# A change to a kernel

A Trainium2 kernel in raw Bass. Each change is traced through the code before it is run; then its result is given, and at the end why.

## The inputs

From the reference program:

~~~python
kernel_name = 'mk_sandwich_d1_jaxref_r8_9905da'
_drawn_inputs = setup_inputs
def setup_inputs(seed: int=0):
    np.random.seed(seed)
    _w = jnp.asarray
    def _L0_attn_setup():
        import jax, jax.numpy as jnp
        import numpy as np
        B, N, D = (8, 256, 128)
        key = jax.random.key(seed)
        k1, k2, k3, k4 = jax.random.split(key, 4)
        data = jax.random.normal(k1, (B, N, D), dtype=jnp.float32)
        W1 = jax.random.normal(k2, (1, D), dtype=jnp.float32) * 0.02
        b1 = jnp.zeros((D,), dtype=jnp.float32)
        W2 = jax.random.normal(k3, (2 * D, D), dtype=jnp.float32) * 0.02
        return {'data': data, 'W1': W1, 'b1': b1, 'W2': W2}
    _L0_attn_in = _L0_attn_setup()
    def _L0_ffn_setup():
        import jax, jax.numpy as jnp
        import numpy as np
        D_IN, D_HID = (128, 512)
        def _ternary(key, shape):
            return jax.random.randint(key, shape, -1, 2).astype(jnp.float32)
        def _tlin(x, w, s):
            return jnp.einsum('bsi,oi->bso', x, w) * s
        key = jax.random.key(seed)
        ks = jax.random.split(key, 12)
        inv = lambda fan: 1.0 / np.sqrt(fan).astype(np.float32)
        return {'x': jax.random.normal(ks[0], (4, 256, D_IN), dtype=jnp.float32), 'w1_w': _ternary(ks[1], (D_HID, D_IN)), 'w1_s': jax.random.uniform(ks[2], (D_HID,), dtype=jnp.float32) * inv(D_IN), 'w2_w': _ternary(ks[3], (D_HID, D_IN)), 'w2_s': jax.random.uniform(ks[4], (D_HID,), dtype=jnp.float32) * inv(D_IN), 'h1_w': _ternary(ks[5], (D_HID, D_HID)), 'h1_s': jax.random.uniform(ks[6], (D_HID,), dtype=jnp.float32) * inv(D_HID), 'h2_w': _ternary(ks[7], (D_HID, D_HID)), 'h2_s': jax.random.uniform(ks[8], (D_HID,), dtype=jnp.float32) * inv(D_HID), 'w3_w': _ternary(ks[9], (D_IN, D_HID)), 'w3_s': jax.random.uniform(ks[10], (D_IN,), dtype=jnp.float32) * inv(D_HID)}
    _L0_ffn_in = _L0_ffn_setup()
    _d = {'L0_attn_data': _L0_attn_in['data'], 'L0_attn_W1': _L0_attn_in['W1'], 'L0_attn_b1': _L0_attn_in['b1'], 'L0_attn_W2': _L0_attn_in['W2'], 'L0_ffn_w1_w': _L0_ffn_in['w1_w'], 'L0_ffn_w1_s': _L0_ffn_in['w1_s'], 'L0_ffn_w2_w': _L0_ffn_in['w2_w'], 'L0_ffn_w2_s': _L0_ffn_in['w2_s'], 'L0_ffn_h1_w': _L0_ffn_in['h1_w'], 'L0_ffn_h1_s': _L0_ffn_in['h1_s'], 'L0_ffn_h2_w': _L0_ffn_in['h2_w'], 'L0_ffn_h2_s': _L0_ffn_in['h2_s'], 'L0_ffn_w3_w': _L0_ffn_in['w3_w'], 'L0_ffn_w3_s': _L0_ffn_in['w3_s']}
    _x0 = _d['L0_attn_data']
    _d['L0_attn_data'] = jax.random.normal(jax.random.fold_in(jax.random.key(seed), 1), (2, 1024, 128), dtype=_x0.dtype)
    del _x0
    return _d
def setup_inputs(seed=0):
    import zlib
    import numpy as np
    out = dict(_drawn_inputs(seed))
    spreads = {'L0_attn_b1': (0.0, 0.269)}
    factors = {}
    for name, (base, spread) in spreads.items():
        noise = np.random.default_rng([zlib.crc32(name.encode()), seed]).standard_normal(out[name].shape)
        drawn = base * np.exp(spread * noise) if base else spread * noise
        out[name] = jnp.asarray(drawn.astype(out[name].dtype))
    for name, factor in factors.items():
        out[name] = (out[name] * factor).astype(out[name].dtype)
    return out
~~~

## The kernel

This version passes the check below. Parts that the changes do not touch are left out, as marked.

~~~python
from contextlib import ExitStack
import concourse.bass as bass
from concourse import mybir
ALU = mybir.AluOpType
ACT = mybir.ActivationFunctionType
AX = mybir.AxisListType
F32 = mybir.dt.float32
F16 = mybir.dt.float16
I32 = mybir.dt.int32
P = 128
EPS = 1e-5
MIN_SQ = 1e-12
N_SCALE = 256.0
W_SCALE = 64.0
LO_SCALE = 2048.0
GT = 4
GW = GT * P
def build(nc, data, identity, cols, attn_w, up_w, h1_w, h2_w, w3_w, s3_row, out):
    D = data.shape[1]
    HID = w3_w.shape[0]
    assert D == P
    M = HID // P
    G = data.shape[0] // GW
    BG = 2
    B = G // BG
    BT = BG * GT
    BW = BG * GW
    units = [(i * GT + t, h) for i in range(BG) for h in range(BG) for t in range(GT)]
    NU = len(units)
    UH = NU // BG
    NS = 2 * HID // 512 + 2 * M + M * D // 512
    x_dram = data.rearrange("(g p t) d -> g p t d", p=P, t=GT)
    out_dram = out.rearrange("(g p t) d -> g p t d", p=P, t=GT)
    with ExitStack() as ctx:
        def sb(name, shape, dt=F32):
            return ctx.enter_context(nc.sbuf_tensor(name, shape, dt))
        def sem(name):
            return ctx.enter_context(nc.semaphore(name))
        x = sb("x", [P, G, GT, D])
        x1 = sb("x1", [P, G, GT, D])
        ident = sb("ident", [P, P])
        ones = sb("ones", [P, P])
        neg_half = sb("neg_half", [P, GT])
        col = sb("col", [P, 4 * M + 2])
        colk = sb("colk", [P, 4 * M + 1])
        s3b = sb("s3b", [P, D])
# ... lines 47 to 57 left out
        mv = sb("mv", [P, 4, G, GT, 2])
        base0 = sb("base0", [P, G, 2 * GT])
        small = sb("small", [P, G, GT])
        root0 = sb("root0", [P, G, 2 * GT])
        pow0 = sb("pow0", [P, G, 2 * GT])
        gq = sb("gq", [P, G, GT])
        base = sb("base", [P, 3, G, GT])
        rstd = sb("rstd", [P, 3, G, GT])
        nrm = sb("nrm", [P, G, GT, D])
# ... lines 67 to 79 left out
        y2 = sb("y2", [P, 2, GT, D])
        a_hi = sb("a_hi", [P, G, GW], F16)
        a_lo = sb("a_lo", [P, G, GW], F16)
# ... lines 83 to 90 left out
        ps_row = ctx.enter_context(nc.psum_tensor("ps_row", [P, 2, 512], F32))
        ps_two = ctx.enter_context(nc.psum_tensor("ps_two", [P, 2, 512], F32))
        ps_up = ctx.enter_context(nc.psum_tensor("ps_up", [P, 4, 512], F32))
        x_in = [sem(f"x_in{g}") for g in range(G)]
        ident_in, cols_in, aw_in, s3_in, up_in, h1_in, h2_in, w3_in = (
            sem(n) for n in ("ident_in", "cols_in", "aw_in", "s3_in", "up_in", "h1_in", "h2_in", "w3_in"))
        ones_set = sem("ones_set")
        pool_step = sem("pool_step")
        vec_step = sem("vec_step")
        z_abs_ready = sem("z_abs_ready")
        z_exp_ready = sem("z_exp_ready")
        base_ready = [sem(f"base_ready{n}") for n in range(4)]
        root_ready = sem("root_ready")
        pow0_ready = sem("pow0_ready")
        gq_ready = sem("gq_ready")
        norm_ready = [None] + [sem(f"norm_ready{n}") for n in range(1, 4)]
        n_rows_vec = sem("n_rows_vec")
        n_rows_pool = sem("n_rows_pool")
        nT_ready = sem("nT_ready")
# ... lines 110 to 115 left out
        z_read = sem("z_read")
# ... lines 117 to 123 left out
        y2_done = sem("y2_done")
        aT_ready = sem("aT_ready")
        a_hi_ready = sem("a_hi_ready")
        a_lo_ready = sem("a_lo_ready")
# ... lines 128 to 148 left out
        out_ready = sem("out_ready")
# ... lines 150 to 157 left out
        def hid_index(layer, g, m):
            b, i = divmod(g, BG)
            return ((b * 2 + layer) * BG + i) * M + m
        HU = 2 * BG * M
        BATCH_TURNS = HU + BG
        DOWN_FIRST, DOWN_LAST = HU - 2, HU + 1
        def hid_turn(n):
            b, k = divmod(n, HU)
            return b * BATCH_TURNS + k + (k >= DOWN_FIRST)
# ... lines 167 to 169 left out
        def turn_read(turn):
# ... lines 171 to 173 left out
            return gelu_done, b * HU + k - (k > DOWN_FIRST) + 1
        def attn_bank(g, second):
            return ps_up[:, 2 * second + g] if g < BG else ps_row[:, g % BG]
        def n_bank(g):
            return ps_row[:, g] if g < BG else ps_up[:, g]
        block = ctx.enter_context(nc.Block())
        @block.sync
        def _(sync):
            sync.dma_start(x[:, 0], x_dram[0]).then_inc(x_in[0], 16)
            sync.dma_start(x[:, 1], x_dram[1]).then_inc(x_in[1], 16)
            sync.dma_start(ident[:], identity).then_inc(ident_in, 16)
            sync.dma_start(aw[:].rearrange("p (k n) -> p k n", k=2), attn_w).then_inc(aw_in, 16)
            sync.dma_start(wf[:, 0:off_hid[0]], up_w).then_inc(up_in, 16)
            sync.dma_start(x[:, 2], x_dram[2]).then_inc(x_in[2], 16)
            sync.dma_start(x[:, 3], x_dram[3]).then_inc(x_in[3], 16)
            sync.dma_start(col[:], cols).then_inc(cols_in, 16)
            for off, w, s in ((off_hid[0], h1_w, h1_in), (off_hid[1], h2_w, h2_in)):
                sync.dma_start(wf[:, off:off + M * HID].rearrange("p (k n) -> p k n", k=M),
                               w.rearrange("(k p) n -> p k n", p=P)).then_inc(s, 16)
            sync.dma_start(wf[:, off_w3:off_w3 + M * D].rearrange("p (k n) -> p k n", k=M),
                           w3_w.rearrange("(k p) n -> p k n", p=P)).then_inc(w3_in, 16)
            sync.dma_start(s3b[:], s3_row.partition_broadcast(P)).then_inc(s3_in, 16)
            for g in range(G):
                sync.wait_ge(out_ready, g + 1)
                sync.dma_start(out_dram[g], x1[:, g]).then_inc(out_stored, 16)
            sync.wait_ge(out_stored, 16 * G)
        @block.gpsimd
        def _(pool):
            steps = [0]
            def step(ins):
                steps[0] += 1
                ins.then_inc(pool_step, 1)
                return steps[0]
            def row_length(g):
                pool.wait_ge(pow0_ready, g + 1)
                s = step(nc.gpsimd.tensor_tensor(gq[:, g], pow0[:, g, 0:GT], pow0[:, g, GT:2 * GT], ALU.mult))
                pool.wait_ge(pool_step, s)
                nc.gpsimd.tensor_tensor(gq[:, g], gq[:, g], base0[:, g, 0:GT], ALU.mult).then_inc(gq_ready, 1)
            def normalise(n, g, src, dst, r, done):
                s = step(nc.gpsimd.tensor_scalar(neg_mean[:, n, g], mv[:, n, g, :, 0], -1.0, 0.0,
                                                 ALU.mult, ALU.add))
                if n:
                    s = step(nc.gpsimd.tensor_tensor(r, base[:, n - 1, g], neg_half[:], ALU.pow))
                pool.wait_ge(pool_step, s)
                for t in range(GT):
                    ins = nc.gpsimd.tensor_scalar(dst[:, t], src[:, t], neg_mean[:, n, g, t:t + 1], r[:, t:t + 1],
                                                  ALU.add, ALU.mult)
                ins.then_inc(done, 1)
            def n_rows(g):
                pool.wait_ge(pow0_ready, g + 1)
                normalise(0, g, x[:, g], nrm[:, g], pow0[:, g, 0:GT], n_rows_pool)
            def norm1(g):
                pool.wait_ge(base_ready[1], g + 1)
                normalise(1, g, y2[:, g % 2], y[:, g % 2], rstd[:, 0, g], norm_ready[1])
            def norm2(g):
                pool.wait_ge(base_ready[2], g + 1)
                pool.wait_ge(nT_ready, g + 1)
                normalise(2, g, x1[:, g], nrm[:, g], rstd[:, 1, g], norm_ready[2])
            def norm3(g):
                pool.wait_ge(base_ready[3], g + 1)
                normalise(3, g, y[:, g % 2], y2[:, g % 2], rstd[:, 2, g], norm_ready[3])
            def result(g):
                pool.wait_ge(norm_ready[3], g + 1)
                nc.gpsimd.tensor_tensor(x1[:, g], x1[:, g], y2[:, g % 2], ALU.add).then_inc(out_ready, 1)
            def softplus_hi(g):
                pool.wait_ge(sp_ready, g + 1)
                nc.gpsimd.tensor_scalar(sp_hi[:, g % 2], sp[:, g % 2], 1.0, 0.0,
                                        ALU.mult, ALU.add).then_inc(sp_hi_ready, 1)
            def up_hi(g):
                for m in range(M):
                    n = M * g + m
                    pool.wait_ge(gate_done, n + 1)
                    nc.gpsimd.tensor_scalar(ho_hi[:, g % BG, m], gate_f[:, n % 2], 1.0 / LO_SCALE, 0.0,
                                            ALU.mult, ALU.add).then_inc(up_hi_ready, 1)
            nc.gpsimd.memset(ones[:], 1.0).then_inc(ones_set, 1)
            pool.wait_ge(pool_step, step(nc.gpsimd.memset(neg_half[:], -0.5)))
            n_rows(1)
            row_length(0)
            n_rows(2)
            n_rows(3)
            row_length(1)
            row_length(2)
            row_length(3)
            softplus_hi(0)
            softplus_hi(1)
            norm1(0)
            norm1(1)
            norm2(0)
            norm2(1)
            softplus_hi(2)
            softplus_hi(3)
            up_hi(0)
            up_hi(1)
            norm1(2)
            norm1(3)
            norm2(2)
            norm2(3)
            norm3(0)
            result(0)
            up_hi(2)
            norm3(1)
            result(1)
            up_hi(3)
            norm3(2)
            norm3(3)
        @block.scalar
        def _(act):
            def root(g):
                act.wait_ge(base_ready[0], g + 1)
                nc.scalar.activation(root0[:, g], base0[:, g], ACT.Sqrt).then_inc(root_ready, 1)
            def squares(i):
                c, w = parts[i]
                act.wait_ge(w_lo_ready, i + 1)
                if i >= 2:
                    act.wait_ge(lo_sq_ready, i - 1)
                nc.scalar.activation(junk[:, i % 2, 0:w], w_lo[:, c:c + w], ACT.Square,
                                     accum_out=lo_sq[:, i:i + 1]).then_inc(lo_sq_ready, 1)
            def n_high(g):
                act.wait_ge(nT_ready, g + 1)
                nc.scalar.copy(n_hi[:, g * GW:(g + 1) * GW], n_bank(g)).then_inc(n_hi_ready, 1)
            def relu_sums(b, us):
                for u in us:
                    i, h = units[u]
                    n = b * NU + u
                    act.wait_ge(sim_ready, n + 1)
                    if n >= 2:
                        act.wait_ge(relu_done, n - 1)
                    nc.scalar.activation(relu[:, n % 2], ps_two[:, n % 2], ACT.Relu,
                                         accum_out=rows[:, b, h, i:i + 1]).then_inc(relu_done, 1)
            def softplus_z(g):
                act.wait_ge(count_ready, g + 1)
                act.wait_ge(colk_ready, 1)
                if g >= 2:
                    act.wait_ge(sp_ready, g - 1)
                w1c, b1c = colk[:, 4 * M:4 * M + 1], col[:, 4 * M + 1:4 * M + 2]
                nc.scalar.activation(z_abs[:, g % 2], ps_row[:, g % 2], ACT.Abs, bias=b1c,
                                     scale=w1c).then_inc(z_abs_ready, 1)
                nc.scalar.activation(z_pos[:, g % 2], ps_row[:, g % 2], ACT.Relu, bias=b1c,
                                     scale=w1c).then_inc(z_read, 1)
            def softplus_ln(g):
                z = z_abs[:, g % 2]
                act.wait_ge(z_abs_ready, g + 1)
                nc.scalar.activation(z, z, ACT.Exp, scale=-1.0).then_inc(z_exp_ready, 1)
                act.wait_ge(z_exp_ready, g + 1)
                nc.scalar.activation(z, z, ACT.Ln, bias=1.0).then_inc(softplus_log, 1)
            def a_high(g):
                act.wait_ge(aT_ready, g + 1)
                nc.scalar.copy(a_hi[:, g], ps_row[:, g % 2]).then_inc(a_hi_ready, 1)
            def silu(g):
                for m in range(M):
                    n = M * g + m
                    act.wait_ge(up_ready, 2 * n + 1)
                    if n >= 2:
                        act.wait_ge(gate_done, n - 1)
                    nc.scalar.activation(silu_f[:, n % 2], ps_up[:, 2 * (m % 2)], ACT.Silu,
                                         scale=colk[:, m:m + 1]).then_inc(silu_done, 1)
# ... lines 330 to 341 left out
                                         scale=scale[:, m:m + 1]).then_inc(gelu_done, 1)
            root(0)
            root(1)
            n_high(0)
            root(2)
            n_high(1)
            root(3)
            nc.scalar.preload_act_table_set("natural_log_exp_and_others")
            act.wait_ge(aw_in, 16)
            nc.scalar.activation(aw_hi[:], aw[:], ACT.Copy, scale=W_SCALE).then_inc(aw_hi_ready, 1)
            relu_sums(0, range(0, 6))
            n_high(2)
            relu_sums(0, [6])
            n_high(3)
            relu_sums(0, range(7, UH + 1))
            softplus_z(0)
            relu_sums(0, range(UH + 1, UH + 3))
            softplus_ln(0)
            relu_sums(0, range(UH + 3, NU))
            squares(0)
            softplus_z(1)
            relu_sums(1, range(0, 1))
            softplus_ln(1)
            relu_sums(1, range(1, NU))
            softplus_z(2)
            softplus_ln(2)
            softplus_z(3)
            softplus_ln(3)
            nc.scalar.preload_act_table_set("silu_and_others")
            a_high(0)
            a_high(1)
            silu(0)
            for i in range(*flag_parts[1]):
                squares(i)
# ... lines 376 to 388 left out
        def _(pe):
            def n_transpose(g):
                if g == 0:
                    pe.wait_ge(ident_in, 16)
                    pe.wait_ge(n_rows_vec, 1)
                else:
                    pe.wait_ge(n_rows_pool, g)
                for t in range(GT):
                    mm = nc.tensor.transpose(n_bank(g)[:, t * P:(t + 1) * P], nrm[:, g, t], ident[:])
                mm.then_inc(nT_ready, 1)
            def similarity(b, us):
                for u in us:
                    i, h = units[u]
                    n = b * NU + u
                    if u in (0, GT):
                        pe.wait_ge(n_lo_ready, BG * b + h + 1)
                    if n >= 2:
                        pe.wait_ge(relu_done, n - 1)
                    r = slice(b * BW + i * P, b * BW + (i + 1) * P)
                    c = slice(b * BW + h * GW, b * BW + (h + 1) * GW)
                    dst = ps_two[:, n % 2]
                    nc.tensor.matmul(dst, n_hi[:, r], n_hi[:, c], start=True, stop=False)
                    nc.tensor.matmul(dst, n_hi[:, r], n_lo[:, c], start=False, stop=False)
                    nc.tensor.matmul(dst, n_lo[:, r], n_hi[:, c], start=False,
                                     stop=True).then_inc(sim_ready, 1)
            def counter(g):
                b, i = divmod(g, BG)
                if b:
                    pe.wait_ge(z_read, g - 1)
                pe.wait_ge(row_ready, g + 1)
                for t in range(GT):
                    j = i * GT + t
                    mm = nc.tensor.matmul(ps_row[:, i, t * P:(t + 1) * P],
                                          row[:, b, j:j + 1].to_broadcast([P, P]), ident[:], start=True, stop=True)
                mm.then_inc(count_ready, 1)
            def row_product(dst, hi, lo, w):
                for t in range(GT):
                    o = dst[:, t * P:(t + 1) * P]
# ... lines 427 to 431 left out
            def attn_data(g):
                if g == 0:
                    pe.wait_ge(aw_lo_ready, 1)
                pe.wait_ge(n_lo_ready, g + 1)
                if g >= BG:
                    pe.wait_ge(a_lo_ready, g - 1)
                c = slice(g * GW, (g + 1) * GW)
                row_product(attn_bank(g, 0), n_hi[:, c], n_lo[:, c], slice(0, D)).then_inc(pa_ready, 1)
            def attn_counter(g):
                pe.wait_ge(sp_hi_ready, g + 1)
                pe.wait_ge(sp_lo_ready, g + 1)
                if g < BG:
                    pe.wait_ge(n_lo_ready, g + 3)
                else:
                    pe.wait_ge(y_done, g + 1)
                row_product(attn_bank(g, 1), sp_hi[:, g % 2], sp_lo[:, g % 2],
                            slice(D, 2 * D)).then_inc(pb_ready, 1)
            def a_transpose(g):
                pe.wait_ge(norm_ready[2], g + 1)
                if g < BG:
                    pe.wait_ge(z_read, g + 3)
                else:
                    pe.wait_ge(y2_done, g + 1)
                for t in range(GT):
                    mm = nc.tensor.transpose(ps_row[:, g % 2, t * P:(t + 1) * P], nrm[:, g, t], ident[:])
                mm.then_inc(aT_ready, 1)
            def product(dst, w_col, hi, lo, first, last, general):
                w = slice(w_col, w_col + P)
                nc.tensor.matmul(dst, w_hi[:, w], hi, start=first, stop=False)
                if general:
                    nc.tensor.matmul(dst, w_lo[:, w], hi, start=False, stop=False)
                return nc.tensor.matmul(dst, w_his[:, w], lo, start=False, stop=last)
            def up(g, general):
                pe.wait_ge(a_hi_ready, g + 1)
                pe.wait_ge(a_lo_ready, g + 1)
                for m in range(M):
                    n = M * g + m
                    if n == 0:
                        pe.wait_ge(y_done, BG)
                    elif n == 1:
                        pe.wait_ge(y2_done, BG)
                    else:
                        pe.wait_ge(gate_done, n - 1)
                    for j in range(2):
                        product(ps_up[:, 2 * (m % 2) + j], off_up + j * HID + m * P, a_hi[:, g], a_lo[:, g],
                                True, True, general).then_inc(up_ready, 1)
            def hidden(layer, g, general, ms=range(M)):
                src_hi, src_lo = ((ho_hi, ho_lo), (he_hi, he_lo))[layer]
                for m in ms:
# ... lines 481 to 484 left out
                    else:
                        pe.wait_ge(relu_done, B * NU)
                    if turn == 0:
                        pe.wait_ge(flag_ready, 2)
# ... lines 489 to 498 left out
            def down(g, general):
                turn = down_turn(g)
                pe.wait_ge(*turn_read(turn - 2))
                for k in range(M):
                    pe.wait_ge(hid_hi_ready, hid_index(1, g, k) + 1)
                    pe.wait_ge(hid_lo_ready, hid_index(1, g, k) + 1)
                    w = slice(off_w3 + k * D, off_w3 + (k + 1) * D)
                    for t in range(GT):
                        o = ps_two[:, turn % 2, t * P:(t + 1) * P]
                        c = slice(t * P, (t + 1) * P)
                        hi, lo = ho_hi[:, g % BG, k, c], ho_lo[:, g % BG, k, c]
                        nc.tensor.matmul(o, hi, w_hi[:, w], start=(k == 0 and t == 0), stop=False)
                        if general:
                            nc.tensor.matmul(o, hi, w_lo[:, w], start=False, stop=False)
                        mm = nc.tensor.matmul(o, lo, w_his[:, w], start=False,
                                              stop=(k == M - 1 and t == GT - 1))
                mm.then_inc(down_ready, 1)
            def flag_total(j):
                pe.wait_ge(lo_any_ready, j + 1)
                if j == 0:
                    pe.wait_ge(ones_set, 1)
                    pe.wait_ge(relu_done, B * NU - 1)
                else:
                    pe.wait_ge(flag_ready, 1)
                nc.tensor.matmul(ps_two[0:1, 0, 0:2], lo_any[:, j:j + 1], ones[:, 0:2], start=True,
                                 stop=True).then_inc(lo_all_ready, 1)
# ... lines 525 to 550 left out
                down(2, general)
                hidden(1, 3, general, range(2, M))
                down(3, general)
            n_transpose(0)
            n_transpose(1)
            similarity(0, range(0, GT))
            n_transpose(2)
            similarity(0, range(GT, GT + 2))
            n_transpose(3)
            similarity(0, range(GT + 2, UH + 2))
            counter(0)
            similarity(0, range(UH + 2, UH + 4))
            attn_data(0)
            similarity(0, range(UH + 4, NU - 1))
            attn_counter(0)
            similarity(0, range(NU - 1, NU))
            attn_data(1)
            similarity(1, range(0, 1))
            counter(1)
            similarity(1, range(1, 8))
            attn_counter(1)
            similarity(1, range(8, 10))
            counter(2)
            similarity(1, range(10, NU))
            a_transpose(0)
            counter(3)
            a_transpose(1)
            flag_total(0)
            pe.wait_ge(w_hi_ready, len(blocks))
            pe.wait_ge(w_his_ready, len(blocks))
# ... lines 581 to 590 left out
        def _(dve):
            steps = [0]
            def step(ins):
                steps[0] += 1
                ins.then_inc(vec_step, 1)
                return steps[0]
            def moments(n, g, src):
# ... lines 598 to 602 left out
                dve.wait_ge(vec_step, e)
            def moments_plus(n, g, src, eps):
                moments(n, g, src)
                nc.vector.tensor_scalar(base[:, n - 1, g], mv[:, n, g, :, 1], eps, None,
                                        ALU.add).then_inc(base_ready[n], 1)
            def ln0(g):
                dve.wait_ge(x_in[g], 16)
                moments(0, g, x[:, g])
                var = mv[:, 0, g, :, 1]
                k = 1.0 / (N_SCALE * N_SCALE)
                step(nc.vector.tensor_scalar(small[:, g], var, EPS, MIN_SQ * k, ALU.add, ALU.mult))
                s = step(nc.vector.tensor_scalar(base0[:, g, GT:2 * GT], var, EPS, None, ALU.add))
                dve.wait_ge(vec_step, s)
                nc.vector.scalar_tensor_tensor(out=base0[:, g, 0:GT], in0=var, scalar=D * k, in1=small[:, g],
                                               op0=ALU.mult, op1=ALU.max).then_inc(base_ready[0], 1)
            def inverse_root(g):
                dve.wait_ge(root_ready, g + 1)
                nc.vector.reciprocal(pow0[:, g], root0[:, g]).then_inc(pow0_ready, 1)
            def n_rows(g):
                dve.wait_ge(pow0_ready, g + 1)
                for t in range(GT):
                    ins = nc.vector.tensor_scalar(nrm[:, g, t], x[:, g, t], mv[:, 0, g, t, 0:1],
                                                  pow0[:, g, t:t + 1], ALU.subtract, ALU.mult)
                ins.then_inc(n_rows_vec, 1)
            def n_low(g):
                dve.wait_ge(n_hi_ready, g + 1)
                c = slice(g * GW, (g + 1) * GW)
                nc.vector.tensor_tensor(n_lo[:, c], n_bank(g), n_hi[:, c], ALU.subtract).then_inc(n_lo_ready, 1)
            def row_sums(g):
                b, i = divmod(g, BG)
                dve.wait_ge(relu_done, b * NU + (i + 1) * UH)
                c = slice(i * GT, (i + 1) * GT)
                nc.vector.tensor_tensor(row[:, b, c], rows[:, b, 0, c], rows[:, b, 1, c],
                                        ALU.add).then_inc(row_ready, 1)
            def softplus_sum(g):
                dve.wait_ge(softplus_log, g + 1)
                dve.wait_ge(z_read, g + 1)
                if g >= 2:
                    dve.wait_ge(sp_lo_ready, g - 1)
                nc.vector.tensor_tensor(sp[:, g % 2], z_abs[:, g % 2], z_pos[:, g % 2], ALU.add).then_inc(sp_ready, 1)
            def softplus_low(g):
                dve.wait_ge(sp_hi_ready, g + 1)
                nc.vector.tensor_tensor(sp_lo[:, g % 2], sp[:, g % 2], sp_hi[:, g % 2],
                                        ALU.subtract).then_inc(sp_lo_ready, 1)
            def scale_data(g):
                dve.wait_ge(pa_ready, g + 1)
                dve.wait_ge(gq_ready, g + 1)
                nc.vector.tensor_tensor(y[:, g % 2], attn_bank(g, 0).rearrange("p (t d) -> p t d", t=GT),
                                        gq[:, g].unsqueeze(2).to_broadcast([P, GT, D]), ALU.mult).then_inc(y_done, 1)
            def attn_out(g):
                dve.wait_ge(pb_ready, g + 1)
                dve.wait_ge(y_done, g + 1)
                nc.vector.tensor_tensor(y2[:, g % 2], attn_bank(g, 1).rearrange("p (t d) -> p t d", t=GT),
                                        y[:, g % 2], ALU.add).then_inc(y2_done, 1)
                dve.wait_ge(y2_done, g + 1)
                moments_plus(1, g, y2[:, g % 2], EPS * W_SCALE * W_SCALE)
            def residual(g):
                dve.wait_ge(norm_ready[1], g + 1)
                s = step(nc.vector.tensor_tensor(x1[:, g], x[:, g], y[:, g % 2], ALU.add))
                dve.wait_ge(vec_step, s)
                moments_plus(2, g, x1[:, g], EPS)
            def scaled_low(dst, src, hi, n):
                return nc.vector.tensor_tensor_reduce(dst, src, hi, LO_SCALE, 0.0, ALU.subtract, ALU.max,
                                                      sink[:, n:n + 1])
            def a_low(g):
                dve.wait_ge(a_hi_ready, g + 1)
                scaled_low(a_lo[:, g], ps_row[:, g % 2], a_hi[:, g], 2 * G * M + g).then_inc(a_lo_ready, 1)
            def up_gate(g):
                def gate(m):
                    n = M * g + m
                    dve.wait_ge(up_ready, 2 * n + 2)
                    dve.wait_ge(silu_done, n + 1)
                    if n >= 2:
                        dve.wait_ge(up_hi_ready, n - 1)
                        dve.wait_ge(up_lo_ready, n - 1)
                    nc.vector.scalar_tensor_tensor(out=gate_f[:, n % 2], in0=ps_up[:, 2 * (m % 2) + 1],
                                                   scalar=colk[:, M + m:M + m + 1], in1=silu_f[:, n % 2],
                                                   op0=ALU.mult, op1=ALU.mult).then_inc(gate_done, 1)
                def low(m):
                    n = M * g + m
                    dve.wait_ge(up_hi_ready, n + 1)
                    nc.vector.scalar_tensor_tensor(out=ho_lo[:, g % BG, m], in0=ho_hi[:, g % BG, m],
                                                   scalar=-LO_SCALE, in1=gate_f[:, n % 2], op0=ALU.mult,
                                                   op1=ALU.add).then_inc(up_lo_ready, 1)
                gate(0)
                for m in range(1, M):
                    gate(m)
                    low(m - 1)
                low(M - 1)
            def hid_low(layer, g, ms=range(M)):
                src, dst = ((he_hi, he_lo), (ho_hi, ho_lo))[layer]
                for m in ms:
                    n = hid_index(layer, g, m)
                    dve.wait_ge(gelu_done, n + 1)
                    scaled_low(dst[:, g % BG, m], gelu_f[:, n % 4], src[:, g % BG, m], n).then_inc(hid_lo_ready, 1)
            def ffn_out(g):
                dve.wait_ge(down_ready, g + 1)
                if g == 0:
                    dve.wait_ge(s3_in, 16)
                nc.vector.tensor_tensor(y[:, g % 2], ps_two[:, down_turn(g) % 2].rearrange("p (t d) -> p t d", t=GT),
                                        s3b[:].unsqueeze(1).to_broadcast([P, GT, D]),
                                        ALU.mult).then_inc(down_read, 1)
                dve.wait_ge(down_read, g + 1)
                moments_plus(3, g, y[:, g % 2], EPS * W_SCALE * W_SCALE)
            def result(g):
                dve.wait_ge(norm_ready[3], g + 1)
                nc.vector.tensor_tensor(x1[:, g], x1[:, g], y2[:, g % 2], ALU.add).then_inc(out_ready, 1)
            def weights_high(n):
                c0, c1, loaded = blocks[n]
                dve.wait_ge(loaded, 16)
                nc.vector.tensor_scalar(w_hi[:, c0:c1], wf[:, c0:c1], W_SCALE, None, ALU.mult).then_inc(w_hi_ready, 1)
                dve.wait_ge(w_hi_ready, n + 1)
                nc.vector.tensor_scalar(w_his[:, c0:c1], w_hi[:, c0:c1], 1.0 / LO_SCALE, None,
                                        ALU.mult).then_inc(w_his_ready, 1)
            def weights_low(i):
                c, w = parts[i]
                nc.vector.scalar_tensor_tensor(out=w_lo[:, c:c + w], in0=wf[:, c:c + w], scalar=W_SCALE,
                                               in1=w_hi[:, c:c + w], op0=ALU.mult,
                                               op1=ALU.subtract).then_inc(w_lo_ready, 1)
            def flag_sum(j):
                first, last = flag_parts[j]
                dve.wait_ge(lo_sq_ready, last)
                nc.vector.tensor_reduce(lo_any[:, j:j + 1], lo_sq[:, first:last], AX.X, ALU.add).then_inc(lo_any_ready, 1)
            def flag_out(j):
                dve.wait_ge(lo_all_ready, j + 1)
                nc.vector.tensor_copy(flag[:, j:j + 1], ps_two[0:1, 0, 0:1]).then_inc(flag_ready, 1)
            ln0(0)
            ln0(1)
            inverse_root(0)
            n_rows(0)
            inverse_root(1)
            ln0(2)
            n_low(0)
            inverse_root(2)
            n_low(1)
            ln0(3)
            inverse_root(3)
            dve.wait_ge(cols_in, 16)
            step(nc.vector.tensor_scalar(colk[:, 0:M], col[:, 0:M], 1.0 / W_SCALE, None, ALU.mult))
            step(nc.vector.tensor_scalar(colk[:, M:2 * M], col[:, M:2 * M], LO_SCALE / W_SCALE, None, ALU.mult))
            step(nc.vector.tensor_scalar(colk[:, 2 * M:4 * M], col[:, 2 * M:4 * M], 1.0 / W_SCALE, None, ALU.mult))
            nc.vector.tensor_scalar(colk[:, 4 * M:4 * M + 1], col[:, 4 * M:4 * M + 1],
                                    1.0 / (N_SCALE * N_SCALE), None, ALU.mult).then_inc(colk_ready, 1)
            dve.wait_ge(aw_hi_ready, 1)
            nc.vector.scalar_tensor_tensor(out=aw_lo[:], in0=aw[:], scalar=W_SCALE, in1=aw_hi[:], op0=ALU.mult,
                                           op1=ALU.subtract).then_inc(aw_lo_ready, 1)
            weights_high(0)
            weights_low(0)
            n_low(2)
            n_low(3)
            row_sums(0)
            weights_high(1)
            softplus_sum(0)
            scale_data(0)
            softplus_low(0)
            row_sums(1)
            weights_low(1)
            weights_high(2)
            weights_high(3)
            scale_data(1)
            softplus_sum(1)
            attn_out(0)
            softplus_low(1)
            weights_low(2)
            flag_sum(0)
            residual(0)
            attn_out(1)
            row_sums(2)
            weights_low(3)
            residual(1)
            row_sums(3)
            weights_low(4)
            weights_low(5)
            softplus_sum(2)
            flag_out(0)
            a_low(0)
            softplus_low(2)
            softplus_sum(3)
            a_low(1)
            softplus_low(3)
            up_gate(0)
            scale_data(2)
# ... lines 785 to 814 left out
def kernel(**inputs):
# ... lines 816 to 834 left out
    dram = [nc.dram_tensor(n, a.shape, mybir.dt.from_np(a.dtype), kind="ExternalInput").ap()
            for n, a in arrays.items()]
    out = nc.dram_tensor("out", tokens.shape, F32, kind="ExternalOutput").ap()
# ... lines 838 to 841 left out
~~~

## The check

Each version is built for the chip and then run in the instruction-level simulator with its race detector on. The run must end, and the outputs must be finite and agree with the reference within bounds. A version can fail by a data race, a semaphore race, a deadlock, NaN or inf, wrong values, a read of memory that it has not written, or a refusal by the build. The simulator fills memory that was never written with NaN and refuses most reads of bytes that still belong to an earlier tile.

## Change 1, to the kernel above

~~~diff
--- before.py
+++ after.py
@@ -13,6 +13,7 @@
 N_SCALE = 256.0
 W_SCALE = 64.0
 LO_SCALE = 2048.0
+WARM_UP = 8
 GT = 4
 GW = GT * P
 def build(nc, data, identity, cols, attn_w, up_w, h1_w, h2_w, w3_w, s3_row, out):
@@ -40,7 +41,8 @@
         x1 = sb("x1", [P, G, GT, D])
         ident = sb("ident", [P, P])
         ones = sb("ones", [P, P])
-        neg_half = sb("neg_half", [P, GT])
+        neg_half = sb("neg_half", [P, 2 * GT])
+        warm = sb("warm", [P, 512], F16)
         col = sb("col", [P, 4 * M + 2])
         colk = sb("colk", [P, 4 * M + 1])
         s3b = sb("s3b", [P, D])
@@ -95,10 +97,13 @@
         ident_in, cols_in, aw_in, s3_in, up_in, h1_in, h2_in, w3_in = (
             sem(n) for n in ("ident_in", "cols_in", "aw_in", "s3_in", "up_in", "h1_in", "h2_in", "w3_in"))
         ones_set = sem("ones_set")
+        warm_set = sem("warm_set")
         pool_step = sem("pool_step")
         vec_step = sem("vec_step")
         z_abs_ready = sem("z_abs_ready")
         z_exp_ready = sem("z_exp_ready")
+        rstd_ready = [None] + [sem(f"rstd_ready{n}") for n in (1, 2, 3)]
+        centred = [None, sem("centred1"), None, sem("centred3")]
         base_ready = [sem(f"base_ready{n}") for n in range(4)]
         root_ready = sem("root_ready")
         pow0_ready = sem("pow0_ready")
@@ -174,6 +179,8 @@
             return gelu_done, b * HU + k - (k > DOWN_FIRST) + 1
         def attn_bank(g, second):
             return ps_up[:, 2 * second + g] if g < BG else ps_row[:, g % BG]
+        def a_bank(g):
+            return attn_bank(g, 1)
         def n_bank(g):
             return ps_row[:, g] if g < BG else ps_up[:, g]
         block = ctx.enter_context(nc.Block())
@@ -209,29 +216,30 @@
                 s = step(nc.gpsimd.tensor_tensor(gq[:, g], pow0[:, g, 0:GT], pow0[:, g, GT:2 * GT], ALU.mult))
                 pool.wait_ge(pool_step, s)
                 nc.gpsimd.tensor_tensor(gq[:, g], gq[:, g], base0[:, g, 0:GT], ALU.mult).then_inc(gq_ready, 1)
-            def normalise(n, g, src, dst, r, done):
+            def rstd_pow(n, g):
+                pool.wait_ge(base_ready[n], g + 1)
+                nc.gpsimd.tensor_tensor(rstd[:, n - 1, g], base[:, n - 1, g], neg_half[:, 0:GT],
+                                        ALU.pow).then_inc(rstd_ready[n], 1)
+            def normalise(n, g, src, dst, r, ts, done):
                 s = step(nc.gpsimd.tensor_scalar(neg_mean[:, n, g], mv[:, n, g, :, 0], -1.0, 0.0,
                                                  ALU.mult, ALU.add))
-                if n:
-                    s = step(nc.gpsimd.tensor_tensor(r, base[:, n - 1, g], neg_half[:], ALU.pow))
                 pool.wait_ge(pool_step, s)
-                for t in range(GT):
+                for t in ts:
                     ins = nc.gpsimd.tensor_scalar(dst[:, t], src[:, t], neg_mean[:, n, g, t:t + 1], r[:, t:t + 1],
                                                   ALU.add, ALU.mult)
                 ins.then_inc(done, 1)
-            def n_rows(g):
+            def inverse_root(g):
+                pool.wait_ge(base_ready[0], g + 1)
+                nc.gpsimd.tensor_tensor(pow0[:, g], base0[:, g], neg_half[:], ALU.pow).then_inc(pow0_ready, 1)
+            def n_rows(g, ts=range(GT)):
                 pool.wait_ge(pow0_ready, g + 1)
-                normalise(0, g, x[:, g], nrm[:, g], pow0[:, g, 0:GT], n_rows_pool)
-            def norm1(g):
-                pool.wait_ge(base_ready[1], g + 1)
-                normalise(1, g, y2[:, g % 2], y[:, g % 2], rstd[:, 0, g], norm_ready[1])
+                normalise(0, g, x[:, g], nrm[:, g], pow0[:, g, 0:GT], ts, n_rows_pool)
             def norm2(g):
-                pool.wait_ge(base_ready[2], g + 1)
-                pool.wait_ge(nT_ready, g + 1)
-                normalise(2, g, x1[:, g], nrm[:, g], rstd[:, 1, g], norm_ready[2])
+                pool.wait_ge(rstd_ready[2], g + 1)
+                normalise(2, g, x1[:, g], nrm[:, g], rstd[:, 1, g], range(GT), norm_ready[2])
             def norm3(g):
-                pool.wait_ge(base_ready[3], g + 1)
-                normalise(3, g, y[:, g % 2], y2[:, g % 2], rstd[:, 2, g], norm_ready[3])
+                pool.wait_ge(rstd_ready[3], g + 1)
+                normalise(3, g, y[:, g % 2], y2[:, g % 2], rstd[:, 2, g], range(GT), norm_ready[3])
             def result(g):
                 pool.wait_ge(norm_ready[3], g + 1)
                 nc.gpsimd.tensor_tensor(x1[:, g], x1[:, g], y2[:, g % 2], ALU.add).then_inc(out_ready, 1)
@@ -245,37 +253,44 @@
                     pool.wait_ge(gate_done, n + 1)
                     nc.gpsimd.tensor_scalar(ho_hi[:, g % BG, m], gate_f[:, n % 2], 1.0 / LO_SCALE, 0.0,
                                             ALU.mult, ALU.add).then_inc(up_hi_ready, 1)
+            nc.gpsimd.memset(warm[:], 0.0).then_inc(warm_set, 1)
             nc.gpsimd.memset(ones[:], 1.0).then_inc(ones_set, 1)
             pool.wait_ge(pool_step, step(nc.gpsimd.memset(neg_half[:], -0.5)))
-            n_rows(1)
+            n_rows(1, range(0, GT // 2))
             row_length(0)
+            row_length(1)
+            inverse_root(2)
             n_rows(2)
+            inverse_root(3)
             n_rows(3)
-            row_length(1)
             row_length(2)
             row_length(3)
             softplus_hi(0)
+            rstd_pow(1, 0)
             softplus_hi(1)
-            norm1(0)
-            norm1(1)
-            norm2(0)
-            norm2(1)
+            rstd_pow(2, 0)
+            rstd_pow(1, 1)
+            rstd_pow(2, 1)
             softplus_hi(2)
             softplus_hi(3)
             up_hi(0)
             up_hi(1)
-            norm1(2)
-            norm1(3)
+            rstd_pow(1, 2)
+            rstd_pow(2, 2)
             norm2(2)
+            rstd_pow(1, 3)
+            rstd_pow(2, 3)
             norm2(3)
+            rstd_pow(3, 0)
             norm3(0)
             result(0)
             up_hi(2)
+            rstd_pow(3, 1)
             norm3(1)
             result(1)
             up_hi(3)
-            norm3(2)
-            norm3(3)
+            rstd_pow(3, 2)
+            rstd_pow(3, 3)
         @block.scalar
         def _(act):
             def root(g):
@@ -318,7 +333,7 @@
                 nc.scalar.activation(z, z, ACT.Ln, bias=1.0).then_inc(softplus_log, 1)
             def a_high(g):
                 act.wait_ge(aT_ready, g + 1)
-                nc.scalar.copy(a_hi[:, g], ps_row[:, g % 2]).then_inc(a_hi_ready, 1)
+                nc.scalar.copy(a_hi[:, g], a_bank(g)).then_inc(a_hi_ready, 1)
             def silu(g):
                 for m in range(M):
                     n = M * g + m
@@ -342,34 +357,34 @@
                                          scale=scale[:, m:m + 1]).then_inc(gelu_done, 1)
             root(0)
             root(1)
+            nc.scalar.preload_act_table_set("natural_log_exp_and_others")
             n_high(0)
-            root(2)
             n_high(1)
-            root(3)
-            nc.scalar.preload_act_table_set("natural_log_exp_and_others")
             act.wait_ge(aw_in, 16)
             nc.scalar.activation(aw_hi[:], aw[:], ACT.Copy, scale=W_SCALE).then_inc(aw_hi_ready, 1)
-            relu_sums(0, range(0, 6))
+            relu_sums(0, range(0, 5))
             n_high(2)
-            relu_sums(0, [6])
+            relu_sums(0, range(5, UH))
+            softplus_z(0)
+            relu_sums(0, range(UH, UH + 2))
+            softplus_ln(0)
+            relu_sums(0, range(UH + 2, UH + 4))
             n_high(3)
-            relu_sums(0, range(7, UH + 1))
-            softplus_z(0)
-            relu_sums(0, range(UH + 1, UH + 3))
-            softplus_ln(0)
-            relu_sums(0, range(UH + 3, NU))
-            squares(0)
+            relu_sums(0, range(UH + 4, NU))
             softplus_z(1)
             relu_sums(1, range(0, 1))
             softplus_ln(1)
-            relu_sums(1, range(1, NU))
+            squares(0)
+            relu_sums(1, range(1, 12))
             softplus_z(2)
+            a_high(0)
+            relu_sums(1, range(12, 14))
             softplus_ln(2)
+            relu_sums(1, range(14, NU))
+            a_high(1)
             softplus_z(3)
             softplus_ln(3)
             nc.scalar.preload_act_table_set("silu_and_others")
-            a_high(0)
-            a_high(1)
             silu(0)
             for i in range(*flag_parts[1]):
                 squares(i)
@@ -390,8 +405,9 @@
             def n_transpose(g):
                 if g == 0:
                     pe.wait_ge(ident_in, 16)
-                    pe.wait_ge(n_rows_vec, 1)
-                else:
+                if g < 2:
+                    pe.wait_ge(n_rows_vec, g + 1)
+                if g:
                     pe.wait_ge(n_rows_pool, g)
                 for t in range(GT):
                     mm = nc.tensor.transpose(n_bank(g)[:, t * P:(t + 1) * P], nrm[:, g, t], ident[:])
@@ -434,7 +450,7 @@
                     pe.wait_ge(aw_lo_ready, 1)
                 pe.wait_ge(n_lo_ready, g + 1)
                 if g >= BG:
-                    pe.wait_ge(a_lo_ready, g - 1)
+                    pe.wait_ge(z_read, g + 1)
                 c = slice(g * GW, (g + 1) * GW)
                 row_product(attn_bank(g, 0), n_hi[:, c], n_lo[:, c], slice(0, D)).then_inc(pa_ready, 1)
             def attn_counter(g):
@@ -448,12 +464,10 @@
                             slice(D, 2 * D)).then_inc(pb_ready, 1)
             def a_transpose(g):
                 pe.wait_ge(norm_ready[2], g + 1)
-                if g < BG:
-                    pe.wait_ge(z_read, g + 3)
-                else:
+                if g >= BG:
                     pe.wait_ge(y2_done, g + 1)
                 for t in range(GT):
-                    mm = nc.tensor.transpose(ps_row[:, g % 2, t * P:(t + 1) * P], nrm[:, g, t], ident[:])
+                    mm = nc.tensor.transpose(a_bank(g)[:, t * P:(t + 1) * P], nrm[:, g, t], ident[:])
                 mm.then_inc(aT_ready, 1)
             def product(dst, w_col, hi, lo, first, last, general):
                 w = slice(w_col, w_col + P)
@@ -469,7 +483,7 @@
                     if n == 0:
                         pe.wait_ge(y_done, BG)
                     elif n == 1:
-                        pe.wait_ge(y2_done, BG)
+                        pe.wait_ge(a_lo_ready, BG)
                     else:
                         pe.wait_ge(gate_done, n - 1)
                     for j in range(2):
@@ -551,30 +565,32 @@
                 down(2, general)
                 hidden(1, 3, general, range(2, M))
                 down(3, general)
+            pe.wait_ge(warm_set, 1)
+            for _ in range(WARM_UP):
+                nc.tensor.matmul(ps_up[:, 0], warm[:, 0:P], warm[:], start=True, stop=True)
             n_transpose(0)
             n_transpose(1)
-            similarity(0, range(0, GT))
+            similarity(0, range(0, 6))
             n_transpose(2)
-            similarity(0, range(GT, GT + 2))
+            similarity(0, range(6, UH + 1))
+            counter(0)
+            similarity(0, range(UH + 1, UH + 4))
             n_transpose(3)
-            similarity(0, range(GT + 2, UH + 2))
-            counter(0)
-            similarity(0, range(UH + 2, UH + 4))
             attn_data(0)
-            similarity(0, range(UH + 4, NU - 1))
+            similarity(0, range(UH + 4, NU))
             attn_counter(0)
-            similarity(0, range(NU - 1, NU))
-            attn_data(1)
             similarity(1, range(0, 1))
             counter(1)
-            similarity(1, range(1, 8))
+            attn_data(1)
+            similarity(1, range(1, 7))
             attn_counter(1)
-            similarity(1, range(8, 10))
+            similarity(1, range(7, 9))
             counter(2)
-            similarity(1, range(10, NU))
+            similarity(1, range(9, 12))
             a_transpose(0)
+            similarity(1, range(12, NU))
+            a_transpose(1)
             counter(3)
-            a_transpose(1)
             flag_total(0)
             pe.wait_ge(w_hi_ready, len(blocks))
             pe.wait_ge(w_his_ready, len(blocks))
@@ -618,9 +634,9 @@
             def inverse_root(g):
                 dve.wait_ge(root_ready, g + 1)
                 nc.vector.reciprocal(pow0[:, g], root0[:, g]).then_inc(pow0_ready, 1)
-            def n_rows(g):
+            def n_rows(g, ts):
                 dve.wait_ge(pow0_ready, g + 1)
-                for t in range(GT):
+                for t in ts:
                     ins = nc.vector.tensor_scalar(nrm[:, g, t], x[:, g, t], mv[:, 0, g, t, 0:1],
                                                   pow0[:, g, t:t + 1], ALU.subtract, ALU.mult)
                 ins.then_inc(n_rows_vec, 1)
@@ -656,17 +672,31 @@
                                         y[:, g % 2], ALU.add).then_inc(y2_done, 1)
                 dve.wait_ge(y2_done, g + 1)
                 moments_plus(1, g, y2[:, g % 2], EPS * W_SCALE * W_SCALE)
+                centre(1, g, y[:, g % 2], y2[:, g % 2])
+            def centre(n, g, dst, src):
+                nc.vector.tensor_tensor(dst, src, mv[:, n, g, :, 0].unsqueeze(2).to_broadcast([P, GT, D]),
+                                        ALU.subtract).then_inc(centred[n], 1)
             def residual(g):
-                dve.wait_ge(norm_ready[1], g + 1)
-                s = step(nc.vector.tensor_tensor(x1[:, g], x[:, g], y[:, g % 2], ALU.add))
+                dve.wait_ge(rstd_ready[1], g + 1)
+                dve.wait_ge(centred[1], g + 1)
+                for t in range(GT):
+                    s = step(nc.vector.scalar_tensor_tensor(out=x1[:, g, t], in0=y[:, g % 2, t],
+                                                            scalar=rstd[:, 0, g, t:t + 1], in1=x[:, g, t],
+                                                            op0=ALU.mult, op1=ALU.add))
                 dve.wait_ge(vec_step, s)
                 moments_plus(2, g, x1[:, g], EPS)
+            def norm2(g):
+                dve.wait_ge(rstd_ready[2], g + 1)
+                for t in range(GT):
+                    ins = nc.vector.tensor_scalar(nrm[:, g, t], x1[:, g, t], mv[:, 2, g, t, 0:1],
+                                                  rstd[:, 1, g, t:t + 1], ALU.subtract, ALU.mult)
+                ins.then_inc(norm_ready[2], 1)
             def scaled_low(dst, src, hi, n):
                 return nc.vector.tensor_tensor_reduce(dst, src, hi, LO_SCALE, 0.0, ALU.subtract, ALU.max,
                                                       sink[:, n:n + 1])
             def a_low(g):
                 dve.wait_ge(a_hi_ready, g + 1)
-                scaled_low(a_lo[:, g], ps_row[:, g % 2], a_hi[:, g], 2 * G * M + g).then_inc(a_lo_ready, 1)
+                scaled_low(a_lo[:, g], a_bank(g), a_hi[:, g], 2 * G * M + g).then_inc(a_lo_ready, 1)
             def up_gate(g):
                 def gate(m):
                     n = M * g + m
@@ -704,9 +734,16 @@
                                         ALU.mult).then_inc(down_read, 1)
                 dve.wait_ge(down_read, g + 1)
                 moments_plus(3, g, y[:, g % 2], EPS * W_SCALE * W_SCALE)
+                if g >= BG:
+                    centre(3, g, y2[:, g % 2], y[:, g % 2])
             def result(g):
-                dve.wait_ge(norm_ready[3], g + 1)
-                nc.vector.tensor_tensor(x1[:, g], x1[:, g], y2[:, g % 2], ALU.add).then_inc(out_ready, 1)
+                dve.wait_ge(rstd_ready[3], g + 1)
+                dve.wait_ge(centred[3], g - 1)
+                for t in range(GT):
+                    ins = nc.vector.scalar_tensor_tensor(out=x1[:, g, t], in0=y2[:, g % 2, t],
+                                                         scalar=rstd[:, 2, g, t:t + 1], in1=x1[:, g, t],
+                                                         op0=ALU.mult, op1=ALU.add)
+                ins.then_inc(out_ready, 1)
             def weights_high(n):
                 c0, c1, loaded = blocks[n]
                 dve.wait_ge(loaded, 16)
@@ -729,14 +766,13 @@
             ln0(0)
             ln0(1)
             inverse_root(0)
-            n_rows(0)
             inverse_root(1)
+            n_rows(0, range(GT))
+            n_rows(1, range(GT // 2, GT))
             ln0(2)
             n_low(0)
-            inverse_root(2)
             n_low(1)
             ln0(3)
-            inverse_root(3)
             dve.wait_ge(cols_in, 16)
             step(nc.vector.tensor_scalar(colk[:, 0:M], col[:, 0:M], 1.0 / W_SCALE, None, ALU.mult))
             step(nc.vector.tensor_scalar(colk[:, M:2 * M], col[:, M:2 * M], LO_SCALE / W_SCALE, None, ALU.mult))
@@ -748,37 +784,39 @@
                                            op1=ALU.subtract).then_inc(aw_lo_ready, 1)
             weights_high(0)
             weights_low(0)
+            weights_high(1)
             n_low(2)
+            row_sums(0)
+            weights_low(1)
+            scale_data(0)
+            softplus_sum(0)
+            weights_high(2)
+            softplus_low(0)
             n_low(3)
-            row_sums(0)
-            weights_high(1)
-            softplus_sum(0)
-            scale_data(0)
-            softplus_low(0)
             row_sums(1)
-            weights_low(1)
-            weights_high(2)
+            weights_low(2)
+            scale_data(1)
+            attn_out(0)
+            softplus_sum(1)
+            residual(0)
+            softplus_low(1)
             weights_high(3)
-            scale_data(1)
-            softplus_sum(1)
-            attn_out(0)
-            softplus_low(1)
-            weights_low(2)
             flag_sum(0)
-            residual(0)
+            weights_low(3)
+            norm2(0)
+            row_sums(2)
             attn_out(1)
-            row_sums(2)
-            weights_low(3)
+            weights_low(4)
             residual(1)
+            a_low(0)
+            weights_low(5)
+            norm2(1)
+            softplus_sum(2)
             row_sums(3)
-            weights_low(4)
-            weights_low(5)
-            softplus_sum(2)
+            softplus_low(2)
+            a_low(1)
             flag_out(0)
-            a_low(0)
-            softplus_low(2)
             softplus_sum(3)
-            a_low(1)
             softplus_low(3)
             up_gate(0)
             scale_data(2)
~~~

### Trace

1. The hunks in diff order.
- `WARM_UP`; `neg_half` widens to `[P, 2 * GT]`; new `warm`, `warm_set`, `rstd_ready`, `centred`.
- `a_bank(g)` is `attn_bank(g, 1)`.
- Pool: `rstd_pow`, `inverse_root` and `normalise(ts)` come in. `norm1` goes, the `nT_ready` wait goes, and the program is reordered.
- ACT: `root(2)` and `root(3)` go; `a_high` reads `a_bank`; reordering.
- PE: split waits in `n_transpose`; `attn_data` waits on `z_read`; `a_transpose` uses a new bank; `up` waits on `a_lo_ready`; warm-up matmuls; reordering.
- DVE: `n_rows(g, ts)`, `centre`, new `residual`, `norm2`, `result`; `a_low` reads `a_bank`; reordering.

2. Warm-up. `memset(warm[:], 0.0)` incs `warm_set`, and PE waits for 1. Eight matmuls write bank `ps_up[:, 0]`, 512 fp32, which is one bank. The first later user is `attn_data(0)`, on PE too, and nobody reads the bank before it. `warm` costs 1 KiB per partition, so no sum is formed. F16 operands are legal and the zeros are written before the read.

3. Can `pow0_ready` be met by the wrong increment, now that DVE makes two and Pool two? Pool's first wait is `n_rows(1, ...)`, for 2. Only DVE's `inverse_root(0)` and `(1)` can supply that. Pool's own increments to 3 and 4 follow it, so each value has one source. `inverse_root(2)` waits `base_ready[0]` >= 3; the upper half of `base0` was waited by `vec_step` before that increment. `neg_half` is 8 wide, like `base0[:, g]`, and its memset is waited as pool step 1.

4. Group 1 rows: Pool writes t=0,1 and DVE t=2,3. PE for g=1 waits `n_rows_vec` >= 2 and `n_rows_pool` >= 1. For g=2,3 it waits Pool counts 2 and 3. All four tiles have a writer before the transpose.

5. The removed `nT_ready` wait before `nrm` is overwritten. DVE `norm2(0)` follows `n_low(0)`, which waited `n_hi_ready`, which waited `nT_ready`. For g=1 the chain is the same. Pool `norm2(2)` waits `rstd_ready[2]` >= 3, hence `base_ready[2]` >= 3, hence DVE work after `n_low(3)`. All transposes have been read by then.

6. `norm_ready[2]` has two sources: DVE gives 1 and 2, Pool 3 and 4. DVE `a_low(1)` waits `a_hi_ready` 2, which came through `aT_ready` 2, for which PE had waited `norm_ready[2]` 2. `a_low(1)` precedes `scale_data(2)`, so DVE's residual for g=2 and Pool's third increment come later. The order is forced.

7. PSUM banks. Group 0: `n_bank(2)` = `ps_up[:, 2]` is read by `n_low(2)`. `attn_counter(0)` waits `n_lo_ready` >= 3 and writes it. `attn_out(0)` reads it, and `a_transpose(0)` waits `norm_ready[2]` >= 1, which follows that read on DVE. ACT reads it next, then `a_low(0)` after `a_hi_ready`. Group 1 does the same in bank 3, with `n_lo_ready` >= 4. `up` n=0 takes banks 0 and 1 after `y_done` >= 2. n=1 takes banks 2 and 3 after `a_lo_ready` >= 2, which covers both readers of both banks.

8. `attn_data(2)` writes `ps_row[:, 0]`. The last reader is `softplus_z(2)`, whose second activation makes `z_read` 3; the wait is g+1 = 3. For g=3 it is 4, bank 1. `a_transpose(2)` waits `y2_done` >= 3, the read of that same bank. `counter(2)` waits `z_read` >= 1 and `counter(3)` waits 2, each matching its bank's previous reader.

9. Deadlock, first batch. ACT relu 0..4 need sims 0..4; `n_high(2)` needs `n_transpose(2)` after sim 5, which waits `relu_done` 4. `softplus_z(0)` follows relu 7; `counter(0)` follows sim 8, which waits 7, and `row_sums(0)` waits 8. Relu 8..11 need sims 9..11 after `counter(0)`, and `n_high(3)` needs `n_transpose(3)` after sim 11. `attn_counter(0)` needs `softplus_low(0)`, which follows `scale_data(0)`, fed by the earlier `attn_data(0)`. None closes a cycle.

10. Middle batch. DVE `scale_data(1)` needs `attn_data(1)`, after sim 16 (waits relu 15) and `counter(1)` (row 2). DVE passed `row_sums(1)` earlier. `attn_out(0)` feeds `rstd_pow(1, 0)`, which precedes `softplus_hi(1)` on Pool, so `residual(0)` can finish before `softplus_low(1)`. `norm2(0)` gets `rstd_pow(2, 0)`. `counter(2)` needs `row_sums(2)`, which waits relu 24, and sim 24 is already past. `a_transpose(0)` follows u=11, and ACT `a_high(0)` sits after relu u=11.

11. End of that batch. `a_low(0)` precedes `norm2(1)`; it needs only `a_high(0)`. `a_transpose(1)` follows all sims. ACT reaches `a_high(1)` after `softplus_ln(2)`, which needs `counter(2)` only. `row_sums(3)` waits relu 32, then `counter(3)` runs, then `softplus_z(3)`, with `flag_total(0)` behind it and `flag_out(0)` after. Pool `rstd_pow(2, 1)` precedes `softplus_hi(2)`; `residual(1)` feeds it earlier on DVE. This drains.

12. Softplus slots: `softplus_hi(2)` overwrites `sp_hi[:, 0]`, read by PE in `attn_counter(0)`. It waits `sp_ready` 3 from `softplus_sum(2)`, which follows `attn_out(0)` and its `pb_ready` wait. Slot 1 is covered by `attn_out(1)`.

13. Values. `centre` gives y2 minus mean after `moments` has waited its step. `residual` waits `centred[1]` and `rstd_ready[1]` and forms y·rstd + x. The DVE page of the Trainium skill warns that a same-engine read after write needs a semaphore; here `vec_step`, `centred` and `y2_done` are waited. `scalar_tensor_tensor` with a [P,1] SBUF scalar is legal. DVE `result` uses `centred[3]` >= g-1: 1 for g=2, 2 for g=3, matching the `g >= BG` increments.

14. Does `centre(3, 2, ...)` on DVE overwrite `y2[:, 0]` while Pool `result(0)` reads it? There is no direct wait. `up_hi(2)` follows `result(0)` on Pool; `low(m)` of `up_gate(2)` waits `up_hi_ready` >= 9 or more, and `ffn_out(2)` depends on the layer it feeds. For slot 1, `up_hi(3)` follows `result(1)` and the waits are 13 to 16. The GPSIMD page of the Trainium skill has each core finish its share of N before N+1, so `up_hi` complete means `result` complete. The DVE tail and `hidden` are partly left out, but the `ho_lo` data dependence holds on the printed lines. The same chain orders DVE's third `out_ready` after Pool's two.

15. `norm3(0)` on Pool writes `y2[:, 0]`, last read by `centre(1, 2)`. Pool has by then passed `rstd_pow(2, 3)`, which needs `residual(3)`. `rstd_pow(1, 2)`, `(2, 2)`, `norm2(2)`, `(1, 3)` could lock if DVE ran `residual(3)` before `residual(2)`; the order is in left-out lines and nothing printed suggests it.

16. `weights_low(2)` now precedes `weights_high(3)`. `parts` is left out. With 5632 columns in six parts, part 2 lies within blocks 0 to 2, already high; parts 3 and later follow `weights_high(3)`.

17. No fault was found. The riskiest new access is the DVE write of `y2` in `centre(3, g)` against Pool's `result(g - 2)`, closed by `dve.wait_ge(up_hi_ready, n + 1)` in `low`. The remaining doubt lies in the left-out tail. The forecast is a pass.

Verdict before the run: it passes the check (chance of passing: 86 in 100).

### Result

The version passed the check.

## Why change 1 passed

A near version deadlocked:

~~~text
DeadlockException: Deadlock detected!
simulate(): machine quiescent with 29 timeline(s) still parked — deadlock:
  core 0 I-133: parked on SemWait { wait: SyncWait { sync_type: semaphore, id: 144, ant_name: Some("sp_ready"), wait_mode: sem_ge_imm, wait_value: Some(4), wait_reg: None }, receive_overhead_ns: 35 }
  core 0 I-2667: parked on SemWait { wait: SyncWait { sync_type: semaphore, id: 152, ant_name: Some("a_hi_ready"), wait_mode: sem_ge_imm, wait_value: Some(2), wait_reg: None }, receive_overhead_ns: 7 }
[cut]
~~~

From that version to this one:

~~~diff
--- before.py
+++ after.py
@@ -180,4 +180,6 @@
         def attn_bank(g, second):
             return ps_up[:, 2 * second + g] if g < BG else ps_row[:, g % BG]
+        def a_bank(g):
+            return attn_bank(g, 1)
         def n_bank(g):
             return ps_row[:, g] if g < BG else ps_up[:, g]
@@ -332,5 +334,5 @@
             def a_high(g):
                 act.wait_ge(aT_ready, g + 1)
-                nc.scalar.copy(a_hi[:, g], ps_row[:, g % 2]).then_inc(a_hi_ready, 1)
+                nc.scalar.copy(a_hi[:, g], a_bank(g)).then_inc(a_hi_ready, 1)
             def silu(g):
                 for m in range(M):
@@ -449,5 +451,5 @@
                 pe.wait_ge(n_lo_ready, g + 1)
                 if g >= BG:
-                    pe.wait_ge(a_lo_ready, g - 1)
+                    pe.wait_ge(z_read, g + 1)
                 c = slice(g * GW, (g + 1) * GW)
                 row_product(attn_bank(g, 0), n_hi[:, c], n_lo[:, c], slice(0, D)).then_inc(pa_ready, 1)
@@ -463,10 +465,8 @@
             def a_transpose(g):
                 pe.wait_ge(norm_ready[2], g + 1)
-                if g < BG:
-                    pe.wait_ge(z_read, g + 3)
-                else:
+                if g >= BG:
                     pe.wait_ge(y2_done, g + 1)
                 for t in range(GT):
-                    mm = nc.tensor.transpose(ps_row[:, g % 2, t * P:(t + 1) * P], nrm[:, g, t], ident[:])
+                    mm = nc.tensor.transpose(a_bank(g)[:, t * P:(t + 1) * P], nrm[:, g, t], ident[:])
                 mm.then_inc(aT_ready, 1)
             def product(dst, w_col, hi, lo, first, last, general):
@@ -484,5 +484,5 @@
                         pe.wait_ge(y_done, BG)
                     elif n == 1:
-                        pe.wait_ge(y2_done, BG)
+                        pe.wait_ge(a_lo_ready, BG)
                     else:
                         pe.wait_ge(gate_done, n - 1)
@@ -697,5 +697,5 @@
             def a_low(g):
                 dve.wait_ge(a_hi_ready, g + 1)
-                scaled_low(a_lo[:, g], ps_row[:, g % 2], a_hi[:, g], 2 * G * M + g).then_inc(a_lo_ready, 1)
+                scaled_low(a_lo[:, g], a_bank(g), a_hi[:, g], 2 * G * M + g).then_inc(a_lo_ready, 1)
             def up_gate(g):
                 def gate(m):
~~~

The easiest break is the end of the second batch. PE runs `a_transpose(1)` before `counter(3)`, and ACT runs `a_high(1)` before `softplus_z(3)`.

In the near version `a_transpose` wrote `ps_row[:, g % 2]` and, for `g < BG`, held `pe.wait_ge(z_read, g + 3)`. For g=1 that is `z_read` 4, which only `softplus_z(3)` supplies. That call needs `count_ready` 4 from `counter(3)`, queued behind the waiting transpose. On ACT it also stands behind `a_high(1)`, which needs that same transpose.

The message fits. `sp_ready` 4 is `softplus_hi(3)`, short of group 3's softplus. `a_hi_ready` 2 is likely `a_low(1)`. Group 0 got through because its wait of 3 was met by `softplus_z(2)`. PE's own parked wait would be in the cut part.

Here `a_bank(g)` sends groups 0 and 1 to `ps_up[:, 2 + g]`, so `if g >= BG:` can drop the `z_read` wait. The bank's earlier reader, `attn_out(g)`, precedes `norm_ready[2]` on DVE. Its next writer, `up` with n=1, waits `pe.wait_ge(a_lo_ready, BG)`.

The deciding rule comes from the code: an in-order engine cannot reach an instruction that its own earlier wait depends on.

The trace in hindsight. The forecast was right. Steps 7 and 11 decided it: the new banks' readers and writers, then the drain with `a_transpose(1)` ahead of `counter(3)`. Step 11 did not say that this order works only because the transpose no longer waits on `z_read`.

Step 9 is false in "Relu 8..11 need sims 9..11 after counter(0)": relu 8 needs sim 8, which stands before `counter(0)`; only relus 9 to 11 need the later sims. Its finding stands.

Steps 14 and 15 rested partly on the left-out DVE tail, and step 16 guessed at `parts`. The pass settles these doubts for the simulator; the chip was not run.

To carry over. When a transpose is moved ahead of a counter on an in-order queue, check that no wait before it needs a result of that counter. If its PSUM bank moves to avoid this, recheck the new bank's last reader and next writer.
